# A change to a kernel

A Trainium2 kernel in raw Bass. Each change is traced through the code before it is run; then its result is given, and at the end why.

## The inputs

From the reference program:

~~~python
kernel_name = 'mk_vit_tower_d1_tok_img768_r4_8bcfc3'
~~~

The reference program's inputs, by name, type and shape:

~~~text
x: float32 [64, 3, 224, 224]
L0_tok_W: float32 [768, 192]
L0_tok_b: float32 [192]
L0_tok_pos_table: float32 [197, 192]
L0_tok_class_token: float32 [1, 1, 192]
L0_attn_w_qkv: float32 [576, 192]
L0_attn_b_qkv: float32 [576]
L0_attn_w_proj: float32 [192, 192]
L0_attn_b_proj: float32 [192]
L0_ffn_w1: float32 [192, 96]
L0_ffn_b1: float32 [96]
L0_ffn_w2: float32 [96, 8]
L0_ffn_b2: float32 [8]
L0_ffn_down_w: float32 [8, 192, 256]
L0_ffn_down_b: float32 [8, 256]
L0_ffn_up_w: float32 [8, 256, 192]
L0_ffn_gamma: float32 [192]
L0_ffn_beta: float32 [192]
~~~

## The kernel

This version passes the check below. Parts that the changes do not touch are left out, as marked.

~~~python
from contextlib import ExitStack
import numpy as np
import concourse.bass as bass
from concourse import mybir
F32 = mybir.dt.float32
BF16 = mybir.dt.bfloat16
F16 = mybir.dt.float16
I32 = mybir.dt.int32
U32 = mybir.dt.uint32
ALU = mybir.AluOpType
ACT = mybir.ActivationFunctionType
AXL = mybir.AxisListType
RMAX = bass.bass_isa.ReduceOp.max
B, C_IMG, HW, PATCH = 64, 3, 224, 16
D = 192
SIDE = HW // PATCH
SEQ = SIDE * SIDE + 1
TOK = B * SEQ
HEADS, HD = 12, 16
SLOT = 32
GRP = 3
# ... lines 22 to 28 stand in the diff
LN_EPS = 1e-5
TOPK_EPS = 1e-8
MAGIC = 12582912.0
D1 = D - 128
KB = D1 + 3
SPAD = 256
PCOL = 200
BLK = 512
NBLK = TOK // BLK
TAIL = TOK % 128
ZW = D + 4
TROWS = 256
REGION = (NBLK + 1) * BLK + TROWS
ZROWS = EXP * REGION + TROWS
YROWS = (NBLK + 1) * BLK
NTILES = 108
NOWHERE = 1 << 24
R = 6
LAG = 2
WSCALE = 64.0
COUPLES = B // 2
UNITS = 10
TILES = 37
ROUND = 2 * UNITS
LAST_UNIT = UNITS - 1
LASTS = 36
LAST_AT = 34
STAMP = 69
ORDER_MAX = (0, 1, 2, 6, 9, 7, 3, 8, 4, 5)
ORDER_OUT = (0, 1, 2, 3, 6, 7, 8, 9, 4, 5)
PARTS = 3 * LASTS
VP = 2 * HEADS * SLOT
VW = 2 * VP + 2 * D
def need(eng, sem, value):
    if isinstance(value, int) and value <= 0:
        return
    eng.wait_ge(sem, value)
def need_apart(eng, sem, value, tick):
    need(eng, sem, value)
    if not isinstance(value, int):
        eng.sem_inc(tick, 1)
def repeat(eng, n, body, first=1):
    for i in range(first):
        body(i, False)
    with eng.Fori(first, n - 1) as i:
        body(i, False)
    body(n - 1, True)
def size(u):
    return 4 if u < 8 else u - 6
def at(u):
    return 4 * u if u < 9 else 34
def tiles_before(order, v):
    return sum(size(order[x % UNITS]) for x in range(v))
def lasts_before(order, v):
    return sum(order[x % UNITS] == LAST_UNIT for x in range(v))
def earlier(i, v, slots):
    back = [x for x in range(v - 1, v - 1 - ROUND, -1) if (x % ROUND) % slots == v % slots][0]
    return (i, back) if back >= 0 else (i - 1, back + ROUND)
def columns(flat, u):
    if u < 6:
        g, x = u // 2, u % 2
        return flat[:, 12 * x:12 * x + 12].rearrange("p (b y) -> p b y", y=6)[:, :, 2 * g:2 * g + 2]
    if u < 8:
        return flat[:, 24 + 6 * (u - 6):30 + 6 * (u - 6)].rearrange("p (b y) -> p b y", y=3)[:, :, 0:2]
    return flat[:, 24 + 6 * (u - 8):30 + 6 * (u - 8)].rearrange("p (b y) -> p b y", y=3)[:, :, 2]
def places(u):
    if u < 6:
        return [(k, 12 * (u % 2) + 6 * (k // 2) + 2 * (u // 2) + k % 2) for k in range(4)]
    if u < 8:
        return [(k, 24 + 6 * (u - 6) + 3 * (k // 2) + k % 2) for k in range(4)]
    if u == 8:
        return [(0, 26), (2, 29)]
    return [(0, LASTS), (1, 32), (2, 35)]
def stamped(tile, s, m):
    v = tile[:, s, m].rearrange("p (g x) -> p g x", x=STAMP)[:, :, 0:60]
    return v.rearrange("p g (a y) -> p g a y", y=15)[:, :, :, 0:5]
def ends(tile, s, m):
    v = tile[:, s].rearrange("p g (m t) -> p g m t", m=2)[:, :, m, 192:SEQ]
    return v.rearrange("p g (o t) -> p g o t", o=1).broadcast_to([128, GRP, 4, 5])
def rows_mask(mask):
    return mask[:].rearrange("p (o a q) -> p o a q", o=1, q=1).broadcast_to([128, GRP, 4, 5])
def whole(h, m):
    g, a = h // 4, h % 4
    return 4 * (2 * g + a // 2) + 2 * (a % 2) + m
def rest(h):
    g, a = h // 4, h % 4
    return 24 + 2 * a + g if g < 2 else 32 + a + a // 2
def quantise_inverse(dve, link, out_scale, out_inverse, maximum):
    link(dve.tensor_scalar(out_scale, maximum, 1.0 / QMAX, FLOOR, ALU.mult, ALU.max))
    link(dve.reciprocal(out_inverse, out_scale))
def turn_maxima(nc, p, bank, values, n, sem):
    nc.tensor.transpose(bank[0:n, 0:128], values, p.idf[:]).then_inc(sem, 1)
def spread_maxima(nc, p, bank, n, sem):
    nc.tensor.matmul(bank[:, 128:128 + n], p.ones3[0:n, :], p.diag[0:n, 0:n], start=True, stop=True).then_inc(sem, 1)
def reduce_maxima(dve, p, bank, n, link, row):
    link(dve.tensor_reduce(p.col(row, 0, n), bank[0:n, 0:128], op=ALU.max, axis=AXL.X))
    link(dve.tensor_scalar(p.diag[0:n, 0:n], p.idf[0:n, 0:n], p.col(row, 0, n), None, ALU.mult))
def make_link(eng, sem, start=0):
    count = [start]
    def link(ins):
        count[0] += 1
        ins.then_inc(sem, 1)
        eng.wait_ge(sem, count[0])
    return link
class Program:
    def __init__(self, nc, ctx, ins, out):
        self.nc, self.ins, self.out = nc, ins, out
        self.ctx = ctx
        self.early, self.earlier = ExitStack(), []
        f = F32
        sb = self.sb
        self.hD = nc.dram_tensor("h_rows", (B, SEQ, D), F32, kind="Internal").ap()
        self.h2D = nc.dram_tensor("h2_rows", (B, SEQ, D), F32, kind="Internal").ap()
        self.qD = nc.dram_tensor("q_ints", (COUPLES, 128, 2 * GRP, SEQ), BF16, kind="Internal").ap()
        self.kD = nc.dram_tensor("k_ints", (COUPLES, 128, 2 * GRP, SEQ), BF16, kind="Internal").ap()
        self.vD = nc.dram_tensor("v_ints", (COUPLES, 128, VW), BF16, kind="Internal").ap()
        self.idf = sb("ident_f32", [128, 128], f)
        self.idb = sb("ident_bf16", [128, 128], BF16)
        self.sc = sb("scalars", [128, 48], f)
        self.wp0 = sb("w_proj_q0", [128, D], BF16)
        self.wp1 = sb("w_proj_q1", [KB, D], BF16)
        self.base = sb("list_base", [128, EXP], F32)
        self.ones3 = sb("ones_f32", [3, 128], f)
        self.diag = sb("maxima_diagonal", [3, 3], f)
        self.zs = nc.dram_tensor("listed_rows", (ZROWS, ZW), F32, kind="Internal").ap()
        self.yD = nc.dram_tensor("expert_sums", (2 * YROWS, D), F32, kind="Internal").ap()
    def sb(self, name, shape, dt, ctx=None):
        return (ctx or self.ctx).enter_context(self.nc.sbuf_tensor(name, shape, dt))
    def ps(self, name, shape, dt, ctx):
        return ctx.enter_context(self.nc.psum_tensor(name, shape, dt))
    def sems(self, ctx, prefix, names):
        sems = [ctx.enter_context(self.nc.semaphore(f"{prefix}_{n}")) for n in names.split()]
        if ctx is self.early:
            self.earlier += sems
        return sems
    def far(self, ctx, name, shape, dt):
        return ctx.enter_context(self.nc.sbuf_tensor(name, shape, dt, side="right"))
    def col(self, n, p0=0, p1=128):
        return self.sc[p0:p1, n:n + 1]
(C_ZMAX, C_WMAX, C_PMAX, C_SX, C_SW, C_SP, C_IX, C_IW, C_IP, C_SXW, C_QM, C_KM, C_VM, C_SQ, C_SK, C_SV,
 C_IQ, C_IK, C_IV, C_CQ, C_CK, C_CV, C_ALPHA, C_NALPHA, C_LMIN, C_SA, C_LNSA, C_IALPHA, C_SAV, C_OM, C_SO,
# ... lines 170 to 182 stand in the diff
        p.early, "a", "w_in pos_in id_s pos_s mm_done h_ready st_done ag_done mv_done h_out cls_out cls_st w_max tick_v")
    x_in = p.sems(p.early, "a", " ".join(f"x_in{k}" for k in range(SLOTS)))
    p.id_s, p.mm_done, p.ag_done, p.pos_s = id_s, mm_done, ag_done, pos_s
    PAIRED = B // 2
    ROUNDS = PAIRED // SLOTS
    by_half = lambda v: v.rearrange("p (a n) -> p a n", a=2)
    h4 = p.h[:].rearrange("p (a n) d -> p a n d", a=2)
    mv4 = p.mv[:].rearrange("p (a n) d -> p a n d", a=2)
# ... lines 191 to 199 stand in the diff
        def body(i, last):
            for s in range(SLOTS):
                n = SLOTS * i + s
                sp.wait_ge(mm_done, 2 * n + 2)
                if not last:
                    load(sp, i + 1, s, 0)
                sp.wait_ge(h_ready, 2 * n + 2)
                for a in range(2):
                    sp.dma_start(p.hD[bass.ds(n + a * PAIRED, 1), 1:, :].rearrange("o (h p) d -> p (o h) d", p=HALF),
                                 p.h[:, bass.ds(2 * (n + a * PAIRED), 2), :]).then_inc(h_out, 16)
        repeat(sp, ROUNDS, body)
# ... lines 211 to 217 stand in the diff
        act.dma_start(bias[:], I["L0_tok_b"].rearrange("(o d) -> o d", o=1).broadcast_to([HALF, D])).then_inc(pos_in, 16)
        act.dma_start(p.cls[:], I["L0_tok_class_token"].rearrange("a b d -> (a b) d").broadcast_to([128, D])).then_inc(pos_in, 16)
        act.dma_start(crow[:], pos[0:1, :].broadcast_to([128, D])).then_inc(pos_in, 16)
        for s in range(1, SLOTS):
            load(act, 0, s, 1)
        w = I["L0_attn_w_qkv"]
        act.dma_start(p.w_rows[:, 0:4, :], w[0:512, :].rearrange("(t o) c -> o t c", o=128)).then_inc(p.qkv_in, 16)
        act.dma_start(p.w_rows[0:64, 4, :], w[512:576, :]).then_inc(p.qkv_in, 16)
        act.dma_start(p.w_tail[:, 0, :], I["L0_attn_w_proj"][0:128, :]).then_inc(p.qkv_in, 16)
        act.dma_start(p.w_tail[0:64, 1, :], I["L0_attn_w_proj"][128:192, :]).then_inc(p.qkv_in, 16)
        act.dma_start(p.b_rows[D1:KB], I["L0_attn_b_qkv"].rearrange("(o d) -> o d", o=1).broadcast_to([3, 3 * D])).then_inc(p.qkv_in, 16)
        act.wait_ge(pos_s, 2)
        act.dma_start(p.hD[:, 0, :], p.cls[0:B, :]).then_inc(cls_out, 16)
        def body(i, last):
            for s in range(SLOTS):
                if not last:
                    act.wait_ge(mm_done, 2 * (SLOTS * i + s) + 2)
                    load(act, i + 1, s, 1)
        repeat(act, ROUNDS, body)
        act.wait_ge(cls_out, 16)
    def gpsimd(pool):
        pool.memset(p.idf[:], 0.0).then_inc(id_s, 1)
        pool.wait_ge(id_s, 1)
        pool.affine_select(out=p.idf[:], in_=p.idf[:], compare_op=ALU.not_equal, fill=1.0, base=0,
                           pattern=[[-1, 128]], channel_multiplier=1).then_inc(id_s, 1)
        pool.wait_ge(id_s, 2)
        pool.tensor_copy(p.idb[:], p.idf[:]).then_inc(id_s, 1)
        pool.memset(p.ones3[:], 1.0).then_inc(id_s, 1)
        pool.iota(p.base[:], pattern=[[REGION, EXP]], base=0, channel_multiplier=0,
                  allow_small_or_imprecise_dtypes=True).then_inc(id_s, 1)
    def tensor(pe):
        pe.wait_ge(id_s, 5)
# ... lines 250 to 266 stand in the diff
                    turn_maxima(nc, p, bank, p.pm[:, 1:3], 2, p.red)
                if isinstance(i, int) and i == 0 and s == 2:
                    pe.wait_ge(w_max, 2)
                    spread_maxima(nc, p, bank, 2, p.red)
        repeat(pe, ROUNDS, body)
    def vector(dve):
        link = make_link(dve, cls_st)
        link(dve.memset(p.sc[:], 0.0))
        link(dve.memset(p.col(C_EPS), LN_EPS))
        link(dve.memset(p.mx[:], 0.0))
        dve.wait_ge(pos_in, 64)
        dve.tensor_tensor(posb[:], posb[:], bias[:].rearrange("p (o d) -> p o d", o=1).broadcast_to([HALF, 2, D]), ALU.add).then_inc(pos_s, 1)
        dve.tensor_tensor(p.cls[:], p.cls[:], crow[:], ALU.add).then_inc(pos_s, 1)
        dve.wait_ge(pos_s, 2)
        cst = p.cst
        link(dve.bn_stats(cst[:, 0:6], p.cls[:]))
        link(dve.bn_aggr(cst[:, 6:8], cst[:, 0:6]))
        link(dve.tensor_reduce(cst[:, 8:9], p.cls[:], op=ALU.max, axis=AXL.X))
        link(dve.tensor_reduce(cst[:, 9:10], p.cls[:], op=ALU.min, axis=AXL.X))
        def weight_maxima():
            pm, w_rows, w_tail = p.pm, p.w_rows, p.w_tail
            dve.wait_ge(p.qkv_in, 80)
            link(dve.tensor_reduce(pm[:, 1:2], w_rows[:, 0:4, :], op=ALU.max, axis=AXL.XY, apply_absolute_value=True))
            link(dve.tensor_reduce(cst[0:64, 12:13], w_rows[0:64, 4, :], op=ALU.max, axis=AXL.X, apply_absolute_value=True))
            link(dve.tensor_tensor(pm[0:64, 1:2], pm[0:64, 1:2], cst[0:64, 12:13], ALU.max))
            link(dve.tensor_reduce(pm[:, 2:3], w_tail[:, 0, :], op=ALU.max, axis=AXL.X, apply_absolute_value=True))
            link(dve.tensor_reduce(cst[0:64, 13:14], w_tail[0:64, 1, :], op=ALU.max, axis=AXL.X, apply_absolute_value=True))
            link(dve.tensor_tensor(pm[0:64, 2:3], pm[0:64, 2:3], cst[0:64, 13:14], ALU.max))
            dve.sem_inc(w_max, 1)
        def weight_integers():
            dve.wait_ge(p.red, 2)
            link(dve.tensor_scalar(p.sc[:, C_SW:C_SW + 2], bank[:, 128:130], 1.0 / QMAX, FLOOR, ALU.mult, ALU.max))
            link(dve.reciprocal(p.sc[:, C_IW:C_IW + 2], p.sc[:, C_SW:C_SW + 2]))
            for v, rows, k in ((p.w_rows[:, 0:4], 128, C_IW), (p.w_rows[0:64, 4:5], 64, C_IW),
                               (p.w_tail[:, 0:1], 128, C_IP), (p.w_tail[0:64, 1:2], 64, C_IP)):
                link(dve.tensor_scalar(v, v, p.col(k, 0, rows), MAGIC, ALU.mult, ALU.add))
                link(dve.tensor_scalar(v, v, MAGIC, None, ALU.subtract))
            dve.sem_inc(p.w_ok, 1)
        def body(i, last):
            for s in range(SLOTS):
                n = SLOTS * i + s
                for h in range(2):
                    t = 2 * n + h
                    at = bass.ds(t, 1)
                    row = h4[:, :, at, :].rearrange("p a o d -> p a (o d)")
                    dve.wait_ge(mm_done, t + 1)
                    dve.tensor_tensor(row, mm[h][0:HALF, :, 0:D], posb[:, h:h + 1, :].broadcast_to([HALF, 2, D]),
                                      ALU.add).then_inc(h_ready, 1)
                    dve.wait_ge(h_ready, t + 1)
                    need(dve, ag_done, t - 1)
                    top = by_half(p.hmax[:])[:, :, at].rearrange("p a o -> p (a o)")
                    low = by_half(p.hmin[:])[:, :, at].rearrange("p a o -> p (a o)")
                    dve.tensor_reduce(top, row, op=ALU.max, axis=AXL.X)
                    for a in range(2):
                        ins = dve.bn_stats(st6[:, h, a, :], row[:, a])
                    ins.then_inc(st_done, 1)
                    dve.tensor_reduce(low, row, op=ALU.min, axis=AXL.X)
                    need(dve, mv_done, t - 1)
                    need_apart(dve, st_done, t + 1, tick_v)
                    for a in range(2):
                        ins = dve.bn_aggr(mv[:, h, a, :], st6[:, h, a, :])
                    ins.then_inc(ag_done, 1)
                    dve.wait_ge(ag_done, t + 1)
                    dve.tensor_copy(mv4[:, :, at, :].rearrange("p a o d -> p a (o d)"), mv[:, h]).then_inc(mv_done, 1)
                if isinstance(i, int) and i == 0 and s == 0:
                    weight_maxima()
                if isinstance(i, int) and i == 0 and s == 1:
                    dve.wait_ge(p.red, 1)
                    reduce_maxima(dve, p, bank, 2, link, C_TOP)
                    dve.sem_inc(w_max, 1)
                if isinstance(i, int) and i == 0 and s == 2:
                    weight_integers()
        repeat(dve, ROUNDS, body)
        dve.wait_ge(mv_done, 2 * PAIRED)
    return sync, gpsimd, tensor, scalar, vector
def normalise(p, c):
    nc, I = p.nc, p.ins
    NT = 2 * B
    rstd = p.sb("rstd", [HALF, NT], F32, c)
    t0 = p.sb("row_tmp0", [HALF, NT], F32, c)
    t1 = p.sb("row_tmp1", [HALF, NT], F32, c)
    cw0 = p.sb("w_qkv0", [128, 3 * D], BF16, c)
    bpart = p.sb("bias_parts", [KB, 4, 3 * D], BF16, c)
    y = p.sb("y", [HALF, 2, 2, D], F32, c)
    cy = p.sb("class_y", [128, D], F32, c)
    cst, pm, mx = p.cst, p.pm, p.mx
    pa = [p.ps(f"pa{k}", [128, 512], F32, c) for k in range(2)]
    pq = p.ps("pq", [128, 5, 512], F32, c)
    bank = p.ps("maxima", [128, 512], F32, c)
    (chain, chain_a, w_t, w_out, ones_ok, b_ok, bch, y_ready, t_done, x_ready, cls_t, cls_turned,
     q_done, q_max, red2, eps_ok, max_ok, rows_ok, tick_t) = p.sems(
        p.early, "b", "chain chain_a w_t w_out ones_ok b_ok bch y_ready t_done x_ready cls_t cls_turned "
        "q_done q_max red2 eps_ok max_ok rows_ok tick_t")
    PAIRS = PB // 2
    DOUBLES = ([((q, j), (q, j + 1)) for q in range(PAIRS) for j in (0, 2)]
               + [((q, 4), (q + 1, 4)) for q in range(0, PAIRS, 2)])
    ND = len(DOUBLES)
    CUTS = [ND * w // PB for w in range(PB + 1)]
    def chunk(j):
        return min(128, 3 * D - j * 128)
    x0, x1 = p.x0, p.x1
    cw1 = p.cw1
    def gpsimd(pool):
        def ones(g):
            pool.memset(x1[D1:KB, g * PB:(g + 1) * PB, :], 1.0).then_inc(ones_ok, 1)
        pool.wait_ge(p.mm_done, B)
        ones(0)
        pool.wait_ge(ones_ok, 1)
        link = make_link(pool, bch)
        rows = slice(D1, KB)
        x = p.b_rows[rows]
        pool.wait_ge(rows_ok, 1)
        link(pool.tensor_scalar(x, x, p.col(C_IX, D1, KB), p.col(C_IW, D1, KB), ALU.mult, ALU.mult))
        for j in range(3):
            link(pool.tensor_copy(bpart[rows, j], x))
            if j < 2:
                link(pool.tensor_tensor(x, x, bpart[rows, j], ALU.subtract))
        for j in range(3):
            link(pool.tensor_scalar(bpart[rows, j], bpart[rows, j], p.idf[rows, D1 + j:D1 + j + 1], None, ALU.mult))
        link(pool.tensor_tensor(bpart[rows, 3], bpart[rows, 0], bpart[rows, 1], ALU.add))
        link(pool.tensor_tensor(cw1[rows], bpart[rows, 3], bpart[rows, 2], ALU.add))
        pool.sem_inc(b_ok, 1)
        for g in range(1, NG):
            ones(g)
        pool.wait_ge(ones_ok, NG)
        pool.wait_ge(w_out, 6)
        for to, w in ((p.wslot0, cw0), (p.wslot1, cw1)):
            for t in range(2):
                link(pool.tensor_copy(to[:].rearrange("p g a w -> p (g a) w")[:, :, HD * t:HD * t + HD],
                                      w[:, t * D:(t + 1) * D].rearrange("p (s d) -> p s d", d=HD)))
        link(pool.tensor_copy(p.wv0[:], cw0[:, 2 * D:3 * D]))
    def scalar(act):
        act.wait_ge(eps_ok, 1)
        act.activation(t1[:], p.mv[:, :, 1], ACT.Sqrt, bias=p.col(C_EPS, 0, HALF)).then_inc(chain_a, 1)
        act.activation(cst[:, 10:11], cst[:, 7:8], ACT.Sqrt, bias=p.col(C_EPS)).then_inc(chain_a, 1)
        act.wait_ge(w_t, 1)
        act.copy(cw0[:, 0:512], pq[:, 2, :]).then_inc(w_out, 1)
        act.copy(cw1[0:D1, 0:512], pq[0:D1, 3, :]).then_inc(w_out, 1)
        act.copy(cw0[:, 512:3 * D], pq[:, 4, 0:64]).then_inc(w_out, 1)
        act.copy(cw1[0:D1, 512:3 * D], pq[0:D1, 4, 64:128]).then_inc(w_out, 1)
        act.copy(p.wp0[:], pq[:, 4, 128:128 + D]).then_inc(w_out, 1)
        act.copy(p.wp1[0:D1], pq[0:D1, 4, 128 + D:512]).then_inc(w_out, 1)
        act.wait_ge(rows_ok, 1)
        def normal(i, s, w2):
            t = PB * (2 * i + s) + w2
            b = w2 % 2
            need(act, t_done, t - 1)
            for u in range(2):
                at = 2 * t + u
                ins = act.activation(y[:, b, u, :], p.h[:, bass.ds(at, 1), :].rearrange("p o d -> p (o d)"),
                                     ACT.Identity, scale=rstd[:, bass.ds(at, 1)], bias=t0[:, bass.ds(at, 1)])
            ins.then_inc(y_ready, 1)
        normal(0, 0, 0)
        def body(i, last):
            for s in range(2):
# ... lines 422 to 429 left out
    def tensor(pe):
# ... lines 431 to 444 left out
        turn_maxima(nc, p, bank, pm[:, 0:1], 1, p.red)
        pe.wait_ge(max_ok, 2)
        spread_maxima(nc, p, bank, 1, p.red)
# ... lines 448 to 450 left out
        def turn(i, s, w2):
# ... lines 452 to 455 left out
            for u in range(2):
                cols = slice(u * HALF, (u + 1) * HALF)
                nc.tensor.transpose(pa[b][:, cols], y[:, b, u, 0:128], p.idf[0:HALF, 0:HALF])
                cols = slice(256 + u * HALF, 256 + (u + 1) * HALF)
                done = nc.tensor.transpose(pa[b][0:D1, cols], y[:, b, u, 128:D], p.idf[0:HALF, 0:HALF])
# ... lines 461 to 474 left out
        def body(i, last):
            for s in range(2):
                for w2 in range(PB):
# ... lines 478 to 483 left out
                    if isinstance(i, int) and i == 0 and s == 1 and w2 == 0:
                        pe.wait_ge(w_out, 6)
                        pe.wait_ge(b_ok, 1)
                    if s or not (isinstance(i, int) and i == 0):
# ... lines 488 to 493 left out
        turn_maxima(nc, p, bank, pm[:], 3, red2)
        pe.wait_ge(max_ok, 4)
        spread_maxima(nc, p, bank, 3, red2)
    def vector(dve):
        link = make_link(dve, chain)
        dve.sem_inc(eps_ok, 1)
# ... lines 500 to 510 left out
        link(dve.tensor_tensor(pm[:, 0:1], cst[:, 8:9], cst[:, 10:11], ALU.mult))
        link(dve.tensor_reduce(cst[0:HALF, 11:12], t0[:], op=ALU.max, axis=AXL.X))
        link(dve.tensor_tensor(pm[0:HALF, 0:1], pm[0:HALF, 0:1], cst[0:HALF, 11:12], ALU.max))
        dve.sem_inc(max_ok, 1)
        dve.wait_ge(p.red, 3)
        reduce_maxima(dve, p, bank, 1, link, C_TOP)
        dve.sem_inc(max_ok, 1)
        dve.wait_ge(p.red, 4)
        link(dve.tensor_scalar(p.col(C_SX), bank[:, 128:129], 1.0 / QMAX, FLOOR, ALU.mult, ALU.max))
        link(dve.reciprocal(p.col(C_IX), p.col(C_SX)))
        link(dve.tensor_scalar(rstd[:], rstd[:], p.col(C_IX, 0, HALF), None, ALU.mult))
        link(dve.scalar_tensor_tensor(out=t0[:], in0=mean, scalar=-1.0, in1=rstd[:], op0=ALU.mult, op1=ALU.mult))
        dve.sem_inc(rows_ok, 1)
# ... lines 524 to 526 left out
        dve.sem_inc(cls_t, 1)
# ... lines 528 to 531 left out
        def spread(i, s, w2):
# ... lines 533 to 535 left out
            for dst, src, rows in ((x0, pa[b][:, 0:2 * HALF], 128), (x1, pa[b][0:D1, 256:256 + 2 * HALF], D1)):
                to = dst[0:rows, bass.ds(t, 1), 1:SEQ].rearrange("p o x -> p (o x)")
                ins = dve.tensor_scalar(to, src, MAGIC, MAGIC, ALU.add, ALU.subtract)
            ins.then_inc(x_ready, 1)
        def maxima(g, d):
            dve.wait_ge(q_done, ND * g + d + 1)
            (q, j), _ = DOUBLES[d]
            to = mx[0:chunk(j), bass.ds(g, 1), j:j + 2, q] if j < 4 else mx[0:chunk(j), bass.ds(g, 1), j, q:q + 2]
            dve.tensor_reduce(to.rearrange("p o k -> p (o k)"), pq[0:chunk(j), 2 * (d % 2):2 * (d % 2) + 2, 0:2 * SEQ],
                              op=ALU.max, axis=AXL.X, apply_absolute_value=True).then_inc(q_max, 1)
        def body(i, last):
            for s in range(2):
                for w2 in range(PB):
                    spread(i, s, w2)
                    if s or not (isinstance(i, int) and i == 0):
# ... lines 551 to 557 left out
        link(dve.tensor_copy(pm[:, 0:1], cst[:, 0:1]))
        link(dve.tensor_tensor(pm[0:64, 0:1], pm[0:64, 0:1], cst[0:64, 1:2], ALU.max))
        link(dve.tensor_copy(pm[:, 1:2], cst[:, 2:3]))
        link(dve.tensor_tensor(pm[64:128, 1:2], pm[64:128, 1:2], cst[64:128, 1:2], ALU.max))
        link(dve.tensor_tensor(pm[:, 2:3], cst[:, 3:4], cst[:, 4:5], ALU.max))
        dve.sem_inc(max_ok, 1)
        dve.wait_ge(red2, 1)
        reduce_maxima(dve, p, bank, 3, link, C_TOP)
        dve.sem_inc(max_ok, 1)
        dve.wait_ge(red2, 2)
        s3 = p.sc[:, C_SQ:C_SQ + 3]
        link(dve.tensor_scalar(s3, bank[:, 128:131], p.col(C_SXW), 1.0 / QMAX, ALU.mult, ALU.mult))
# ... lines 570 to 583 left out
def attend_maxima(p):
    nc = p.nc
    with ExitStack() as c:
# ... lines 587 to 608 left out
        with nc.Block() as block:
# ... lines 610 to 631 left out
            def _(pool):
# ... lines 633 to 645 left out
                def copies(n, s):
                    need_apart(pool, qk_done, 6 * (n - 1), tick_p)
                    for x, xl, rows in ((p.x0, xl0, 128), (p.x1, xl1, KB)):
                        v = x[:, bass.ds(2 * n, 2), :]
                        to = xl[:, s].rearrange("p (k m t) -> p k m t", k=2, m=2)
                        pool.tensor_copy(to[:, 0], v[:, :, 128:192]).then_inc(x_ready, 1)
                        pool.tensor_copy(to[:, 1, :, 0:60].rearrange("p m (o t) -> p m o t", t=5),
# ... lines 653 to 666 left out
                def values_second(n, s):
                    need_apart(pool, y_ready, 6 * n + 5, tick_p)
                    for m in range(2):
                        half = slice(64 * m, 64 * m + 64)
                        need_apart(pool, used, 7 * n + 4 + m, tick_p)
                        for a in range(2):
                            src = y[half, 0, 0:D].rearrange("p (j w) -> p j w", w=2 * HD)[:, :, HD * a:HD * a + HD]
                            to = vs[half, s, VP + m * VP // 2:VP + (m + 1) * VP // 2]
                            dst = to.rearrange("p (j w) -> p j w", w=2 * SLOT)[:, :, 48 * a:48 * a + HD]
# ... lines 676 to 807 left out
            def _(act):
                alpha = act.alloc_register("alpha")
                act.reg_load(alpha, p.sc[0:1, C_ALPHA:C_ALPHA + 1].bitcast(I32))
                def body(i, last):
                    for s in range(2):
                        n = 2 * i + s
                        for w in range(UNITS):
# ... lines 815 to 818 left out
                            for k, to in places(u):
                                act.activation(gone[:, v % 2, k], ps[v % 3][:, k, 0:SEQ], ACT.Exp, scale=alpha,
                                               bias=nb[:, s, to:to + 1],
                                               accum_out=p.lsum[:, bass.ds(n * TILES + to, 1)]).then_inc(exp_done, 1)
# ... lines 823 to 863 left out
def attend(p):
# ... lines 865 to 867 left out
    with ExitStack() as c0:
# ... lines 869 to 874 left out
        def place_second(sp, a, m, lo, hi, sem):
            to = p.qD[lo:hi, SLOT * a + HD:SLOT * a + HD + 3, :, 128:192].rearrange("n k (g m) t -> m (k g) n t", m=2)[m]
            sp.dma_start(to, turned[72 + 9 * a:81 + 9 * a, lo:hi, 64 * m:64 * m + 64]).then_inc(sem, 16)
        def place_last(sp, a, k, m, j, sem):
            lo, hi = spans[j]
            to = p.qD[lo:hi, SLOT * a + HD + k, :, 192:SEQ].rearrange("n (g m) t -> m n g t", m=2)[m]
            rows = last_rows[j][k * (hi - lo):(k + 1) * (hi - lo), 64 * m + 15 * a:64 * m + 15 * a + 15]
            sp.dma_start(to, rows.rearrange("n (g t) -> n g t", t=5)).then_inc(sem, 16)
        with ExitStack() as c:
# ... lines 884 to 889 left out
            bank = p.ps("smallest", [128, 512], F32, c)
            chain, low, red, lnd, split, turn, out_a, out_v = p.sems(p.ctx, "d", "chain low red lnd split turn out_a out_v")
# ... lines 892 to 894 left out
            with nc.Block() as block:
# ... lines 896 to 924 left out
                def _(pe):
                    pe.wait_ge(low, 1)
                    turn_maxima(nc, p, bank, p.col(C_TMP), 1, red)
                    pe.wait_ge(low, 2)
                    spread_maxima(nc, p, bank, 1, red)
# ... lines 930 to 935 left out
                def _(dve):
# ... lines 937 to 939 left out
                    dve.sem_inc(low, 1)
                    link(dve.reciprocal(p.col(C_IALPHA), p.col(C_NALPHA)))
                    dve.wait_ge(red, 1)
                    reduce_maxima(dve, p, bank, 1, link, C_TOP)
                    dve.sem_inc(low, 1)
                    for j, (lo, hi) in enumerate(spans):
# ... lines 946 to 962 left out
                        dve.sem_inc(split, 1)
                        if j == 0:
# ... lines 965 to 967 left out
                            dve.wait_ge(red, 2)
                            link(dve.tensor_scalar(p.col(C_TMP), bank[:, 128:129], -1.0, None, ALU.mult))
                            link(dve.reciprocal(p.col(C_MIN), p.col(C_TMP)))
                            link(dve.tensor_scalar(p.col(C_SA), p.col(C_MIN), 1.0 / QMAX, FLOOR, ALU.mult, ALU.max))
                            dve.sem_inc(low, 1)
# ... lines 973 to 983 left out
        with ExitStack() as c:
# ... lines 985 to 995 left out
            (init_v, init_p, l_ready, s_ready, e_ready, p_dve, p_pool, o_done, o_out, o_abs, chain, red, placed, apart, tick_v,
             tick_p) = p.sems(
                p.ctx, "e", "init_v init_p l_ready s_ready e_ready p_dve p_pool o_done o_out o_abs chain red placed apart tick_v "
# ... lines 999 to 1003 left out
            def rounded(eng, i, v):
                pool_first = sum(x % UNITS in ON_POOL for x in range(v))
                if v % UNITS in ON_POOL:
                    need(eng, p_pool, 2 * len(ON_POOL) * i + pool_first + 1)
                else:
                    need(eng, p_dve, 2 * (UNITS - len(ON_POOL)) * i + v - pool_first + 1)
            def rounding(eng, sem, tick, i, s, w):
                n, v, u = 2 * i + s, UNITS * s + w, ORDER_OUT[w]
                need_apart(eng, o_done, 12 * (n - 1), tick)
                need_apart(eng, e_ready, ROUND * i + v + 1, tick)
                eng.tensor_scalar(pr[:, s, at(u):at(u) + size(u), 0:SEQ], ex[:, v % 4, 0:size(u)], 1.0, 128.0,
                                  ALU.mult, ALU.add).then_inc(sem, 1)
            with nc.Block() as block:
# ... lines 1017 to 1083 left out
                def _(pe):
# ... lines 1085 to 1143 left out
                    def body(i, last):
                        for s in range(2):
                            n = 2 * i + s
                            pe.wait_ge(qk_in[s], 32 * i + 32)
                            for w in range(UNITS):
                                scores(i, s, w)
                                if w == 3 and not (isinstance(n, int) and n == 0):
                                    ready(1 - s, i - 1 + s)
                                    products_low(n - 1, 1 - s, 0)
                                if w == 5 and not (isinstance(n, int) and n == 0):
                                    products_low(n - 1, 1 - s, 1)
                                if w == 8 and not (isinstance(n, int) and n == 0):
# ... lines 1156 to 1162 left out
                    turn_maxima(nc, p, pb, p.col(C_TMP), 1, red)
                    pe.wait_ge(chain, 4)
                    spread_maxima(nc, p, pb, 1, red)
# ... lines 1166 to 1181 left out
                def _(dve):
# ... lines 1183 to 1188 left out
                    def outputs(n, t):
                        dve.wait_ge(o_done, 12 * n + (8 if t < 2 else 12))
                        src, o = (pa[:, t], p.o0) if t < 2 else (pb[:], p.o1)
                        first = (2 * n + t % 2) * SEQ
                        less = src[:, SEQ:SEQ + 1]
                        dve.tensor_scalar(o[:, bass.ds(first, SEQ)], src[:, 0:SEQ], less, None, ALU.subtract).then_inc(o_out, 1)
# ... lines 1195 to 1201 left out
                    def body(i, last):
                        for s in range(2):
                            n = 2 * i + s
                            for w in range(UNITS):
                                if w not in ON_POOL:
                                    rounding(dve, p_dve, tick_v, i, s, w)
                                if w in (5, 7, 9) and not (isinstance(n, int) and n == 0):
                                    outputs(n - 1, (5, 7, 9).index(w))
                                if w == 1 and not (isinstance(n, int) and n < 2):
# ... lines 1211 to 1220 left out
                    dve.wait_ge(red, 1)
                    reduce_maxima(dve, p, pb, 1, link, C_TOP)
                    dve.wait_ge(red, 2)
# ... lines 1224 to 1229 left out
def blocks(eng, body, slots=2):
# ... lines 1231 to 1234 left out
    with eng.Fori(1, NBLK // slots) as i:
        round_(i)
    body(NBLK, 0, NBLK // slots, 3)
def is_block(n, values):
    return isinstance(n, int) and n in values
# ... lines 1240 to 1243 left out
def load_rows(eng, sem, buf, s, src, n, nt):
    if nt == 4:
        eng.dma_start(buf[:, s], src[bass.ds(n * BLK, BLK), :].rearrange("(t p) d -> p t d", p=128)).then_inc(sem, 16)
    else:
        eng.dma_start(buf[:, s, 0:2], src[n * BLK:n * BLK + 256, :].rearrange("(t p) d -> p t d", p=128)).then_inc(sem, 16)
        eng.dma_start(buf[0:TAIL, s, 2], src[n * BLK + 256:n * BLK + 256 + TAIL, :]).then_inc(sem, 16)
def store_rows(eng, sem, dst, n, buf, s, nt):
    if nt == 4:
        eng.dma_start(dst[bass.ds(n * BLK, BLK), :].rearrange("(t p) d -> p t d", p=128), buf[:, s]).then_inc(sem, 16)
    else:
        eng.dma_start(dst[n * BLK:n * BLK + 256, :].rearrange("(t p) d -> p t d", p=128), buf[:, s, 0:2]).then_inc(sem, 16)
        eng.dma_start(dst[n * BLK + 256:n * BLK + 256 + TAIL, :], buf[0:TAIL, s, 2]).then_inc(sem, 16)
def landed(i, nt):
    return 16 * i + 16 if nt == 4 else 16 * i + 32
def chain_from(eng, sem, base):
    count = [0]
    def link(ins):
        count[0] += 1
        ins.then_inc(sem, 1)
        eng.wait_ge(sem, base + count[0])
# ... lines 1264 to 1266 left out
def project(p, c):
    nc, I = p.nc, p.ins
# ... lines 1269 to 1316 left out
    def sync(sp):
        def weights(n):
            if is_block(n, [1]):
                sp.dma_start(p.dw0[:], I["L0_ffn_down_w"][:, 0:128, :].rearrange("e c h -> c e h")).then_inc(wts, 16)
            if is_block(n, [2]):
                for half in range(2):
                    sp.dma_start(p.dw1[half * D1:(half + 1) * D1],
                                 I["L0_ffn_down_w"][:, 128:D, :].rearrange("e c h -> c e h")).then_inc(wts, 16)
            if is_block(n, [3]):
                sp.dma_start(p.uw[:], I["L0_ffn_up_w"].rearrange("e (m h) d -> h (e m) d", h=128)).then_inc(wts, 16)
                with nc.allow_non_contiguous_dma("2048 words of bias, once"):
                    sp.dma_start(p.db[:].rearrange("p (x o) -> p x o", o=1),
                                 I["L0_ffn_down_b"].rearrange("e (m h o) -> h (e m) o", h=128, o=1)).then_inc(wts, 16)
# ... lines 1330 to 1359 left out
    def scalar(act):
# ... lines 1361 to 1366 left out
        def body(n, s, i, nt):
# ... lines 1368 to 1379 left out
            for t, rows in tiles(nt):
                at = bass.ds(4 * n + t, 1)
                ins = act.activation(za[0:rows, s, t, 0:D], h2[0:rows, s % 2, t], ACT.Identity, scale=p.rstd2[0:rows, at],
                                     bias=p.nmr2[0:rows, at])
# ... lines 1384 to 1396 left out
    def tensor(pe):
# ... lines 1398 to 1432 left out
        def body(n, s, i, nt):
            first = isinstance(n, int) and n == 0
            if not first:
# ... lines 1436 to 1438 left out
            if not first:
# ... lines 1440 to 1453 left out
    def vector(dve):
# ... lines 1455 to 1517 left out
        link = make_link(dve, bch)
# ... lines 1519 to 1521 left out
        rows = slice(D1, KB)
# ... lines 1523 to 1528 left out
        link(dve.scalar_tensor_tensor(out=bpart[rows, 3], in0=bpart[rows, 1], scalar=p.idf[rows, D1 + 1:D1 + 2],
                                      in1=bpart[rows, 3], op0=ALU.mult, op1=ALU.add))
        link(dve.scalar_tensor_tensor(out=p.wp1[rows], in0=bpart[rows, 2], scalar=p.idf[rows, D1 + 2:D1 + 3],
                                      in1=bpart[rows, 3], op0=ALU.mult, op1=ALU.add))
# ... lines 1533 to 1537 left out
        def body(n, s, i, nt):
# ... lines 1539 to 1560 left out
            at = bass.ds(4 * n, nt)
            dve.reciprocal(p.rstd2[:, at], dev[:, b, 0:nt]).then_inc(rcp, 1)
            dve.wait_ge(rcp, n + 1)
            dve.wait_ge(ags, n + 1)
            dve.scalar_tensor_tensor(out=p.nmr2[:, at], in0=mv[:, 0:nt, 0], scalar=-1.0, in1=p.rstd2[:, at],
# ... lines 1566 to 1578 left out
def plan(p, c, far):
# ... lines 1580 to 1611 left out
    def sync(sp):
        sp.wait_ge(init, 3)
        def pad(first):
            sp.dma_start(p.zs[first, :].rearrange("(q t) d -> q t d", t=2), p.pad[:]).then_inc(p.padded, 16)
        pad(slice(EXP * REGION, EXP * REGION + TROWS))
        sp.wait_ge(starts, 1)
        for k in range(EXP):
            first = sp.value_load(pidu[0:1, k:k + 1], min_val=0, max_val=ZROWS - TROWS)
            pad(bass.ds(first, TROWS))
# ... lines 1621 to 1629 left out
    def vector(dve):
        link = make_link(dve, chain)
# ... lines 1632 to 1636 left out
        dve.sem_inc(starts, 1)
# ... lines 1638 to 1658 left out
        for k in range(1, LAG + R):
            at = lead[:, k:k + NTILES - R + 1:R]
            link(dve.scalar_tensor_tensor(out=code[:], in0=at, scalar=float(EXP ** k), in1=code[:], op0=ALU.mult, op1=ALU.add))
        link(dve.tensor_copy(p.texp[:], code[:]))
        dve.sem_inc(p.tabled, 1)
# ... lines 1664 to 1678 left out
    def gates_vector(dve):
        link = make_link(dve, gchain)
        link(dve.tensor_tensor(p.lg[:].rearrange("p (n t) e -> p n t e", t=4), p.lg[:].rearrange("p (n t) e -> p n t e", t=4),
                               lab[:, :, 0, :].rearrange("p n (t o) -> p n t o", o=1).broadcast_to([128, NBLK + 1, 4, EXP]), ALU.subtract))
        dve.sem_inc(go, 1)
        link(dve.tensor_tensor(pb[:], lab[:, :, 1, :], lab[:, :, 0, :], ALU.subtract))
        dve.sem_inc(go, 1)
# ... lines 1686 to 1697 left out
def experts_of(eng, p, i, k0=0):
    v = eng.value_load(p.texp[0:1, bass.ds(i, 1)], min_val=0, max_val=EXP ** (LAG + R) - 1)
    return {k: (v // EXP ** (k + LAG)) % EXP for k in range(k0, R)}
def experts(p, c, far):
    nc = p.nc
    T = TROWS // 128
# ... lines 1704 to 1706 left out
    to = p.far(far, "row_places", [128, R, T], I32)
# ... lines 1708 to 1742 left out
    def gpsimd(pool):
        def places(i, k):
            need_apart(pool, z_in[k], 16 * i + 16, tick_p)
            need_apart(pool, sent[k], 16 * T * i, tick_p)
            pool.tensor_copy(to[:, k], zin[:, k, :, D:D + 1].rearrange("p t o -> p (t o)")).then_inc(pl, 1)
        def send(i, k):
# ... lines 1749 to 1751 left out
            for t in range(T):
                pool.indirect_dma_start(p.yD[:, :], bass.IndirectOffsetOnAxis(ap=to[:, k, t:t + 1].bitcast(U32), axis=0),
# ... lines 1754 to 1767 left out
    def tensor(pe):
# ... lines 1769 to 1791 left out
        def back_up(i, k, e):
# ... lines 1793 to 1796 left out
            for t in range(T):
                rows = slice(t * 128, (t + 1) * 128)
                first = True
                for m in range(2):
                    cols = bass.ds(e * 2 * D + m * D, D)
                    for w, v in ((p.uh, gh), (p.uh, gl), (p.ul, gh)):
                        last = nc.tensor.matmul(pu[b][:, t, 0:D], v[:, k % G, m, rows], w[:, cols], start=first,
                                                stop=(m == 1 and w is p.ul))
                        first = False
# ... lines 1806 to 1811 left out
        def body(i, last):
            e = experts_of(pe, p, i, -LAG)
            for k in range(R):
# ... lines 1815 to 1818 left out
                elif not (isinstance(i, int) and i == 0):
# ... lines 1820 to 1824 left out
    def scalar(act):
# ... lines 1826 to 1845 left out
        def body(i, last):
            e = experts_of(act, p, i)
            for k in range(R):
# ... lines 1849 to 1852 left out
                elif not (isinstance(i, int) and i == 0):
# ... lines 1854 to 1882 left out
def finish(p, c):
    nc, I = p.nc, p.ins
# ... lines 1885 to 1902 left out
    (init, w_in, zr, dgs, wsum, rsum, sts, ags, ves, rsd, nms, ns, gb, ys, zd, tick_v, tick_t) = p.sems(
        p.ctx, "i", "init w_in zr dgs wsum rsum sts ags ves rsd nms ns gb ys zd tick_v tick_t")
# ... lines 1905 to 1911 left out
    def sync(sp):
        sp.dma_start(gam[:], I["L0_ffn_gamma"].rearrange("(o d) -> o d", o=1).broadcast_to([128, D])).then_inc(w_in, 16)
        sp.dma_start(bet[:], I["L0_ffn_beta"].rearrange("(o d) -> o d", o=1).broadcast_to([128, D])).then_inc(w_in, 16)
# ... lines 1915 to 1929 left out
    def gpsimd(pool):
        pool.memset(half[:], -0.5).then_inc(init, 1)
        pool.wait_ge(init, 1)
        pool.wait_ge(w_in, 32)
# ... lines 1934 to 1964 left out
    def scalar(act):
# ... lines 1966 to 1974 left out
        def body(n, s, i, nt):
            act.wait_ge(h_in[s], landed(i, nt))
            need(act, rsum, n - 3)
            for t, rows in tiles(nt):
                at = bass.ds(4 * n + t, 1)
                ins = act.activation(z[0:rows, s, t], h2[0:rows, s, t], ACT.Identity, scale=p.rstd2[0:rows, at],
                                     bias=p.nmr2[0:rows, at])
# ... lines 1982 to 1994 left out
    def vector(dve):
        dve.wait_ge(w_in, 32)
# ... lines 1997 to 2040 left out
def build(nc, ins, out):
    with ExitStack() as ctx:
        p = Program(nc, ctx, ins, out)
        with ExitStack() as c:
            p.h = p.sb("h_rows_all", [HALF, 2 * B, D], F32, c)
            p.hmax = p.sb("h_max", [HALF, 2 * B], F32, c)
            p.hmin = p.sb("h_min", [HALF, 2 * B], F32, c)
            p.mv = p.sb("h_mean_var", [HALF, 2 * B, 2], F32, c)
# ... lines 2049 to 2052 left out
            p.pm = p.sb("partition_max", [128, 3], F32, c)
            p.cst = p.sb("class_stats", [128, 16], F32, c)
            p.mx = p.sb("qkv_max", [128, NG, 5, PB // 2], F32, c)
            p.qkv_in, p.w_ok, p.red = p.sems(p.early, "a", "qkv_in w_ok red")
# ... lines 2057 to 2117 left out
    p.counted, p.cleared, p.tabled, p.padded, p.hi, p.lo = p.sems(p.ctx, "l", "counted cleared tabled padded hi lo")
# ... lines 2119 to 2169 left out
_INS = ["x", "L0_tok_W", "L0_tok_b", "L0_tok_pos_table", "L0_tok_class_token", "L0_attn_w_qkv", "L0_attn_b_qkv",
# ... lines 2171 to 2185 left out
~~~

## The check

Each version is built for the chip and then run in the instruction-level simulator with its race detector on. The run must end, and the outputs must be finite and agree with the reference within bounds. A version can fail by a data race, a semaphore race, a deadlock, NaN or inf, wrong values, a read of memory that it has not written, or a refusal by the build. The simulator fills memory that was never written with NaN and refuses most reads of bytes that still belong to an earlier tile.

## Change 1, to the kernel above

~~~diff
--- before.py
+++ after.py
@@ -22,7 +22,7 @@
 PB = 8
 NG = B // PB
 HALF = (SEQ - 1) // 2
-SLOTS = 4
+SLOTS = 2
 EXP, HID, GATE = 8, 256, 96
 QMAX = 127.0
 FLOOR = 1e-8
@@ -170,13 +170,13 @@
  C_IO, C_CO, C_SOUT, C_TMP, C_MQ, C_CQK, C_MIN, C_EPS, C_ISOUT, C_ONES, C_TOP) = range(42)
 def embed(p, c):
     nc, I = p.nc, p.ins
-    w_tok = p.sb("w_tok", [128, PATCH, D], F32, c)
+    w_tok = p.sb("w_tok", [96, PATCH // 2, D], F32, c)
     posb = p.sb("posb", [HALF, 2, D], F32, c)
     bias = p.sb("tok_bias", [HALF, D], F32, c)
     st6 = p.sb("bn6", [HALF, 2, 2, 6], F32, c)
     mv = p.sb("mean_var", [HALF, 2, 2, 2], F32, c)
     crow = p.sb("class_row2", [128, D], F32, c)
-    xs = p.sb("x_rows", [128, SLOTS, HW * SIDE], F32, c)
+    xs = p.sb("x_rows", [96, SLOTS, 2, HW * SIDE], F32, c)
     mm = [p.ps(f"mm{k}", [128, 2, 512], F32, c) for k in range(2)]
     bank = p.ps("weight_maxima", [128, 512], F32, c)
     (w_in, pos_in, id_s, pos_s, mm_done, h_ready, st_done, ag_done, mv_done, h_out, cls_out, cls_st, w_max, tick_v) = p.sems(
@@ -191,9 +191,11 @@
     def load(eng, i, s, a):
         b = SLOTS * i + s + a * PAIRED
         for ch in range(C_IMG):
-            rows = I["x"][bass.ds(b, 1), ch].rearrange("o (hp r) w -> (o r) hp w", r=PATCH)
-            at = 64 * a + PATCH * ch
-            eng.dma_start(xs[at:at + PATCH, s, :].rearrange("p (hp w) -> p hp w", w=HW), rows).then_inc(x_in[s], 16)
+            for k in range(2):
+                rows = I["x"][bass.ds(b, 1), ch, :, 8 * k:].rearrange("o (hp r) w -> (o r) hp w", r=PATCH)
+                at = 48 * k + PATCH * ch
+                to = xs[at:at + PATCH, s, a, :].rearrange("p (hp w) -> p hp w", w=HW)
+                eng.dma_start(to[:, :, 0:HW - 8 * k], rows).then_inc(x_in[s], 16)
     def sync(sp):
         for s in range(SLOTS):
             load(sp, 0, s, 0)
@@ -211,7 +213,8 @@
         sp.wait_ge(h_out, 16 * B)
     def scalar(act):
         for a in range(2):
-            act.dma_start(w_tok[64 * a:64 * a + 48], I["L0_tok_W"].rearrange("(q w) d -> q w d", w=PATCH)).then_inc(w_in, 16)
+            act.dma_start(w_tok[48 * a:48 * a + 48],
+                          I["L0_tok_W"].rearrange("(q w) d -> q w d", w=PATCH)[:, 8 * a:8 * a + 8, :]).then_inc(w_in, 16)
         load(act, 0, 0, 1)
         pos = I["L0_tok_pos_table"]
         act.dma_start(posb[:], pos[1:, :].rearrange("(h p) d -> p h d", p=HALF)).then_inc(pos_in, 16)
@@ -250,17 +253,16 @@
         pe.wait_ge(w_in, 32)
         def body(i, last):
             for s in range(SLOTS):
-                pe.wait_ge(x_in[s], 96 * i + 96)
+                pe.wait_ge(x_in[s], 192 * i + 192)
                 for h in range(2):
                     t = 2 * (SLOTS * i + s) + h
                     need(pe, h_ready, t - 1)
-                    for w in range(PATCH):
-                        for a in range(2):
-                            lo = 64 * a
+                    for a in range(2):
+                        for w in range(PATCH // 2):
                             first = HALF * PATCH * h + w
                             last_ins = nc.tensor.matmul(mm[h][0:HALF, a, 0:D],
-                                                        xs[lo:lo + 48, s, first:first + (HALF - 1) * PATCH + 1:PATCH],
-                                                        w_tok[lo:lo + 48, w, :], start=(w == 0), stop=(w == PATCH - 1))
+                                                        xs[:, s, a, first:first + (HALF - 1) * PATCH + 1:PATCH],
+                                                        w_tok[:, w, :], start=(w == 0), stop=(w == PATCH // 2 - 1))
                     last_ins.then_inc(mm_done, 1)
                 if isinstance(i, int) and i == 0 and s == 1:
                     pe.wait_ge(w_max, 1)
~~~

### Trace

1. The hunks in order.
   - `SLOTS = 4` becomes 2. This changes `ROUNDS`, the `x_in` semaphores, the slot dimension of `xs`, and every `for s in range(SLOTS)` on SP, ACT, PE and DVE.
   - `w_tok` goes from [128, 16, 192] to [96, 8, 192], and `xs` from [128, 4, 3136] to [96, 2, 2, 3136].
   - `load` issues two DMAs per channel, at partitions `48 * k + 16 * ch`, the second shifted by 8 columns.
   - The two `w_tok` DMAs now carry 8 of the 16 `w` positions each.
   - PE waits for `192 * i + 192` and runs 8 matmuls of contraction 96 per image half `a`, with `a` outermost.

2. Space. `xs` was 4·3136·4 = 50176 bytes per partition and is now 2·2·3136·4 = 50176. `w_tok` falls from 16·192·4 = 12288 to 6144. Nothing grows.

3. Do the shifted loads fill every element that the matmuls read? For k = 0 the DMA fills all 224 columns of each `hp`. For k = 1 the source is columns 8..223, and the destination is `to[:, :, 0:216]`, so columns 216..223 stay unwritten. The read starts at `first = HALF * PATCH * h + w` with step 16 and 98 elements. HALF·PATCH = 98·16 = 1568 = 7·224, so each `hp` row gives columns 16·wp + w with w ≤ 7, at most 208 + 7 = 215. The final column read at h = 1, w = 7 is 1568 + 7 + 97·16 = 3127, which is 13·224 + 215. The unwritten columns are never read.

4. Do weights and pixels still pair? Partition 48k + 16ch + r of `xs` at column 16·wp + w holds pixel column 16·wp + w + 8k, row r of channel ch. `w_tok[48 * a:48 * a + 48]` holds positions `8 * a:8 * a + 8`, so its entry w at partition 48k + q is weight (q, 8k + w). Summing 96 partitions and 8 values of w covers all 768 products once. The pairing is right.

5. Matmul legality and accumulation. The operands start at partition 0 with 96 rows, the output is 98 partitions by 192 fp32. `mm[h][0:HALF, a, 0:D]` lies in one 2 KiB bank per `a`. The first matmul of each group has `start=(w == 0)` and the last has `stop=(w == PATCH // 2 - 1)`. With `a` outermost one group ends before the next starts, and the groups use different banks. The Trainium skill's PSUM page states that a clear reaches only the bank being written, so the groups do not disturb each other.

6. Semaphore count of `x_in[s]`. One `load` makes 3·2 = 6 DMAs, 96 counts, and a = 0 on SP plus a = 1 on ACT make 192. At i = 0 the wait is 192, at i = 7 it is 1536, at i = 15 it is 3072. The reload of slot s comes after `mm_done` reaches 2n + 2 on both queues, which follows PE's wait for the previous full amount. No partial fill of a later round can stand in for an earlier one.

7. The loops. `ROUNDS` = 32 // 2 = 16, n = 2i + s runs 0..31, and `b = SLOTS * i + s + a * PAIRED` reaches 31 and 63. `mm_done` ends at 64, so `pool.wait_ge(p.mm_done, B)` in `normalise` is met.

8. Which bodies name a particular slot? On PE: `if isinstance(i, int) and i == 0 and s == 1` turns the maxima, and `... and s == 2` does `pe.wait_ge(w_max, 2)` and `spread_maxima(nc, p, bank, 2, p.red)`. On DVE: s == 0 runs `weight_maxima()`, s == 1 waits for `p.red` 1 and runs `reduce_maxima`, and s == 2 runs `weight_integers()`. Does s reach 2? `range(SLOTS)` is now 0, 1. `repeat` calls the body with i = 0 exactly once, then with a loop variable from 1, then with 15. The s == 2 branches of both engines are never emitted, and neither is touched by the diff.

9. First trip by hand. DVE finishes t = 0, 1, waits `p.qkv_in` 80 (five DMAs on ACT), and raises `w_max` to 1. PE, after the s = 1 matmuls, passes `w_max` 1 and its transpose raises `p.red` to 1. DVE passes `p.red` 1, reduces, and raises `w_max` to 2. Nobody waits for that 2. The missing pieces are the spread's `p.red` increment, the writes of `C_SW`, `C_SP`, `C_IW` and `C_IP`, the rounded weights, and `dve.sem_inc(p.w_ok, 1)`. The embedding stage itself still ends, with `p.red` at 1.

10. What does `normalise` then need? PE does `turn_maxima(nc, p, bank, pm[:, 0:1], 1, p.red)`, then `pe.wait_ge(max_ok, 2)`, then `spread_maxima`. DVE raises `max_ok` to 1, then `dve.wait_ge(p.red, 3)`, and only afterwards raises `max_ok` to 2. In the original the counts were turn 1, spread 2, turn 3, spread 4, exactly matching the waits for 3 and 4. After the change PE's turn brings `p.red` only to 2. DVE waits for 3, and PE waits for `max_ok` 2, which stands behind that wait. PE's own spread, which would supply the third increment, is behind its wait. Neither can move.

11. Could hidden lines supply the third count? PE's lines before that turn are left out, and where `p.w_ok` is waited is not shown. The passing counts leave no place for another `p.red` increment before the third: four printed producers meet waits 1 to 4. If PE waits earlier for `p.w_ok`, it stops sooner, also for ever, since the printed increment of that semaphore is in the unreached `weight_integers`.

12. Does a wrong value appear before the stop? `C_IW` remains 0 from the memset, but GpSimd's use of it stands behind `pool.wait_ge(rows_ok, 1)`, which DVE raises only after waits for `p.red` 3 and 4. No output is produced from it.

13. Weighing. The new layout, shift and counts hold; the shrunken `SLOTS` drops the s == 2 work on PE and DVE. The stall follows on every schedule, in `normalise`, with DVE at `p.red` 3 (value at most 2) and PE at or before `max_ok` 2. The forecast is a deadlock.

Verdict before the run: it deadlocks (chance of passing: 2 in 100).

### Result

The version deadlocked.

~~~text
DeadlockException: Deadlock detected!
simulate(): machine quiescent with 65 timeline(s) still parked — deadlock:
  core 0 I-1516: parked on SemWait { wait: SyncWait { sync_type: semaphore, id: 121, ant_name: Some("b_w_t"), wait_mode: sem_ge_imm, wait_value: Some(1), wait_reg: None }, receive_overhead_ns: 8 }
  core 0 I-2526: parked on SemWait { wait: SyncWait { sync_type: semaphore, id: 102, ant_name: Some("a_red"), wait_mode: sem_ge_imm, wait_value: Some(3), wait_reg: None }, receive_overhead_ns: 7 }
[cut]
~~~

## Trying a fix

Steps 8 to 10 found this. The message's `a_red` wait for 3 is DVE's `dve.wait_ge(p.red, 3)`; `b_w_t` is ACT's `act.wait_ge(w_t, 1)`, likely behind PE's stop. Both `s == 2` branches must run at `s == 1`, after the turn and reduction, restoring `p.red` 2 and `w_ok`.

~~~diff
--- before.py
+++ after.py
@@ -268,5 +268,5 @@
                     pe.wait_ge(w_max, 1)
                     turn_maxima(nc, p, bank, p.pm[:, 1:3], 2, p.red)
-                if isinstance(i, int) and i == 0 and s == 2:
+                if isinstance(i, int) and i == 0 and s == 1:
                     pe.wait_ge(w_max, 2)
                     spread_maxima(nc, p, bank, 2, p.red)
@@ -337,5 +337,5 @@
                     reduce_maxima(dve, p, bank, 2, link, C_TOP)
                     dve.sem_inc(w_max, 1)
-                if isinstance(i, int) and i == 0 and s == 2:
+                if isinstance(i, int) and i == 0 and s == 1:
                     weight_integers()
         repeat(dve, ROUNDS, body)
~~~

On trip 0 the order becomes turn, `p.red` 1, reduction, `w_max` 2, spread, `p.red` 2, `weight_integers()`. PE's stop for `w_max` 2 is safe, because DVE needs only the four `mm_done` counts already issued. `normalise` again meets its waits for 3 and 4. No space or count is added. The remaining risk is the new summation order of the embedding, which may move a rounded value, or a fault hidden behind the stall. Chance of passing: 88 in 100.

The patched version passed the check.

The pass confirms that both engines now run their weight steps and that nothing else in change 1 fails this check; the patched version was not run on a chip. It cures the fault. It gives up the slot of matmuls that stood between turn and spread. The forecast's "DVE needs only the four `mm_done` counts" is too narrow: DVE also needs `p.qkv_in` 80 and `p.red` 1. That ACT's `w_t` wait stands behind PE's stop was inferred: the lines that raise `w_t` and those that wait for `p.w_ok` are left out. The printed counts of `p.red` carry the cause without them.

## Why change 1 failed

The rule comes from the code: a wait needs its increments to be emitted, and a branch tied to an index is emitted only if the loop reaches that index. With `SLOTS = 4` the s == 2 pass existed, and that alone protected the spread and `weight_integers()`. A chip would hang too; the Trainium skill's hang-debugging page lists unsatisfiable semaphore waits as a cause.

The trace in hindsight. The forecast was right. Step 8 decided it, and steps 9 and 10 carried the count to the wait for 3. In step 1, "image half `a`" is loose, since `a` picks one of the two images of a pair and `h` the half of an image. Step 10 places PE after its turn, at the wait for `max_ok` 2, with `p.red` at 2; step 11 allows an earlier stop on `p.w_ok`, and the parked ACT wait makes that earlier stop likely, with the count then at 1. Both rest on PE lines left out, and the stall follows either way. The pass of the patched version, with the loads and matmuls unchanged, supports steps 3 to 6 on the shifted layout and the `x_in` counts.

To carry over. When a loop bound such as a slot count shrinks, look for branches tied to a particular index of that loop and for the semaphore increments inside them, then recount the later waits.
